# Recurrent-step gate matmuls narrowed to one copy, with separate filler matmuls added to each step

A Trainium2 kernel in raw Bass, reviewed for correctness before it was run.

## The reference

~~~python
import numpy as np
import jax
import jax.numpy as jnp
def _softmax(x, axis=-1):
    return jax.nn.softmax(x, axis=axis)
def _gelu(x):
    return jax.nn.gelu(x, approximate=True)
def _silu(x):
    return jax.nn.silu(x)
def _sigmoid(x):
    return jax.nn.sigmoid(x)
def _layernorm(x, axis=-1, eps=1e-05):
    m = jnp.mean(x, axis=axis, keepdims=True)
    v = jnp.var(x, axis=axis, keepdims=True)
    return (x - m) / jnp.sqrt(v + eps)
def _scatter_add(tgt, idx, src, axis=0):
    return tgt.at[idx].add(src)
def _segment_sum(src, seg, n):
    return jax.ops.segment_sum(src, seg, n)
kernel_name = 'mk_cond_resid_d2_seqx_r4_da0455'
def setup_inputs(seed: int=0):
    np.random.seed(seed)
    _w = jnp.asarray
    def _rec_inputs():
        import jax
        import jax.numpy as jnp
        _rk = jax.random.key(seed)
        x = -0.000125 + 0.9999 * jax.random.normal(jax.random.fold_in(_rk, 1), (2, 1024, 256), jnp.float32)
        _lenS = 1024 - jax.random.randint(jax.random.fold_in(_rk, 7), (2,), 0, max(1, 1024 // 4) + 1, jnp.int32)
        _lenS2 = 1024 - jax.random.randint(jax.random.fold_in(_rk, 8), (2,), 0, max(1, 1024 // 4) + 1, jnp.int32)
        cond_1024 = -0.00493535 + 1.00056 * jax.random.normal(jax.random.fold_in(_rk, 11), (2, 256), jnp.float32)
        return (x, cond_1024)
    x, cond_1024 = _rec_inputs()
    def _L0_cond_setup():
        import jax, jax.numpy as jnp
        import numpy as np
        import math
        N, T, D, H = (64, 128, 256, 256)
        key = jax.random.key(seed)
        k1, k2, k3, k4 = jax.random.split(key, 4)
        x = jax.random.normal(k1, (N, T, D), dtype=jnp.float32)
        h0 = jax.random.normal(k2, (N, H), dtype=jnp.float32)
        Wx = jax.random.normal(k3, (D, 4 * H), dtype=jnp.float32) / math.sqrt(D)
        Wh = jax.random.normal(k4, (H, 4 * H), dtype=jnp.float32) / math.sqrt(H)
        b = jnp.zeros((4 * H,), dtype=jnp.float32)
        return {'x': x, 'h0': h0, 'Wx': Wx, 'Wh': Wh, 'b': b}
    _L0_cond_all = _L0_cond_setup()
    _L0_cond_in = {k: v for k, v in _L0_cond_all.items() if k in ('Wx', 'Wh', 'b')}
    del _L0_cond_all
    def _L1_cond_setup():
        import jax, jax.numpy as jnp
        import numpy as np
        D_MODEL = 256
        D_FF = 1024
        N_EXPERTS = 8
        TOP_K = 2
        N_SHARED = 2
        B, T = (4, 512)
        key = jax.random.key(seed)
        ks = jax.random.split(key, 9)
        Hs = D_FF // 2
        Hr = D_FF // 4
        inp = {'x': jax.random.normal(ks[0], (B, T, D_MODEL), dtype=jnp.float32), 't_emb': jax.random.normal(ks[1], (B, D_MODEL), dtype=jnp.float32), 'W_router': 0.01 * jax.random.normal(ks[2], (N_EXPERTS, 2 * D_MODEL), dtype=jnp.float32), 'router_bias': jnp.zeros((N_EXPERTS,), dtype=jnp.float32), 's_w1': 0.02 * jax.random.normal(ks[3], (N_SHARED, Hs, D_MODEL), dtype=jnp.float32), 's_w3': 0.02 * jax.random.normal(ks[4], (N_SHARED, Hs, D_MODEL), dtype=jnp.float32), 's_w2': 0.02 * jax.random.normal(ks[5], (N_SHARED, D_MODEL, Hs), dtype=jnp.float32), 'r_w1': 0.02 * jax.random.normal(ks[6], (N_EXPERTS, Hr, D_MODEL), dtype=jnp.float32), 'r_w2': 0.02 * jax.random.normal(ks[7], (N_EXPERTS, D_MODEL, Hr), dtype=jnp.float32)}
        return inp
    _L1_cond_all = _L1_cond_setup()
    _L1_cond_in = {k: v for k, v in _L1_cond_all.items() if k in ('W_router', 'router_bias', 's_w1', 's_w3', 's_w2', 'r_w1', 'r_w2')}
    del _L1_cond_all
    return {'x': x, 'cond_1024': cond_1024, 'L0_cond_Wx': _L0_cond_in['Wx'], 'L0_cond_Wh': _L0_cond_in['Wh'], 'L0_cond_b': _L0_cond_in['b'], 'L1_cond_W_router': _L1_cond_in['W_router'], 'L1_cond_router_bias': _L1_cond_in['router_bias'], 'L1_cond_s_w1': _L1_cond_in['s_w1'], 'L1_cond_s_w3': _L1_cond_in['s_w3'], 'L1_cond_s_w2': _L1_cond_in['s_w2'], 'L1_cond_r_w1': _L1_cond_in['r_w1'], 'L1_cond_r_w2': _L1_cond_in['r_w2']}
def reference(x, cond_1024, L0_cond_Wx, L0_cond_Wh, L0_cond_b, L1_cond_W_router, L1_cond_router_bias, L1_cond_s_w1, L1_cond_s_w3, L1_cond_s_w2, L1_cond_r_w1, L1_cond_r_w2):
    import jax
    import jax.numpy as jnp
    def _L0_cond_ref(x, h0, Wx, Wh, b):
        import jax, jax.numpy as jnp
        import numpy as np
        import math
        N, T, D, H = (64, 128, 256, 256)
        Hdim = h0.shape[1]
        c0 = jnp.zeros_like(h0)
        xW = jnp.einsum('ntd,dk->tnk', x, Wx) + b
        def step(carry, xw_t):
            prev_h, prev_c = carry
            a = xw_t + prev_h @ Wh
            i = jax.nn.sigmoid(a[:, :Hdim])
            f = jax.nn.sigmoid(a[:, Hdim:2 * Hdim])
            o = jax.nn.sigmoid(a[:, 2 * Hdim:3 * Hdim])
            g = jnp.tanh(a[:, 3 * Hdim:])
            next_c = f * prev_c + i * g
            next_h = o * jnp.tanh(next_c)
            return ((next_h, next_c), next_h)
        _, hs = jax.lax.scan(step, (h0, c0), xW)
        return jnp.transpose(hs, (1, 0, 2))
    def _L1_cond_ref(x, t_emb, W_router, router_bias, s_w1, s_w3, s_w2, r_w1, r_w2):
        import jax, jax.numpy as jnp
        import numpy as np
        D_MODEL = 256
        D_FF = 1024
        N_EXPERTS = 8
        TOP_K = 2
        N_SHARED = 2
        B, T = (4, 512)
        Bn, Tn, C = x.shape
        N = Bn * Tn
        x_flat = x.reshape(N, C)
        t_flat = jnp.broadcast_to(t_emb[:, None, :], (Bn, Tn, C)).reshape(N, C)
        shared_out = jnp.zeros_like(x_flat)
        for e in range(N_SHARED):
            h = jax.nn.silu(x_flat @ s_w1[e].T) * (x_flat @ s_w3[e].T)
            shared_out = shared_out + h @ s_w2[e].T
        shared_out = shared_out / N_SHARED
        router_in = jnp.concatenate([x_flat, t_flat], axis=-1)
        s = jax.nn.sigmoid((router_in @ W_router.T).astype(jnp.float32))
        sel_scores = s + router_bias
        _, topk_idx = jax.lax.top_k(sel_scores, TOP_K)
        s_sel = jnp.take_along_axis(s, topk_idx, axis=1)
        denom = jnp.sum(s_sel, axis=1, keepdims=True)
        gates = jnp.where(denom > 1e-09, s_sel / (denom + 1e-09), 1.0 / TOP_K).astype(x.dtype)
        gates_full = jnp.sum(jax.nn.one_hot(topk_idx, N_EXPERTS, dtype=x.dtype) * gates[..., None], axis=1)
        routed_out = jnp.zeros_like(x_flat)
        for e in range(N_EXPERTS):
            h = jax.nn.gelu(x_flat @ r_w1[e].T, approximate=False)
            routed_out = routed_out + h @ r_w2[e].T * gates_full[:, e:e + 1]
        out = (shared_out + routed_out) / (N_SHARED + TOP_K)
        return out.reshape(Bn, Tn, C)
    x = x + _L0_cond_ref(x, cond_1024, L0_cond_Wx, L0_cond_Wh, L0_cond_b)
    x = x + _L1_cond_ref(x, cond_1024, L1_cond_W_router, L1_cond_router_bias, L1_cond_s_w1, L1_cond_s_w3, L1_cond_s_w2, L1_cond_r_w1, L1_cond_r_w2)
    return x
_drawn_inputs = setup_inputs
def setup_inputs(seed=0):
    import zlib
    import numpy as np
    out = dict(_drawn_inputs(seed))
    spreads = {'L0_cond_b': (0.0, 0.1), 'L1_cond_router_bias': (0.0, 0.737)}
    factors = {'cond_1024': 8.0,
     'L1_cond_W_router': 8.0,
     'L1_cond_s_w1': 8.0,
     'L1_cond_s_w3': 8.0,
     'L1_cond_s_w2': 8.0,
     'L1_cond_r_w1': 5.933,
     'L1_cond_r_w2': 5.759}
    for name, (base, spread) in spreads.items():
        noise = np.random.default_rng([zlib.crc32(name.encode()), seed]).standard_normal(out[name].shape)
        drawn = base * np.exp(spread * noise) if base else spread * noise
        out[name] = jnp.asarray(drawn.astype(out[name].dtype))
    for name, factor in factors.items():
        out[name] = (out[name] * factor).astype(out[name].dtype)
    return out
~~~

## The kernel before

This version passed the check below.

~~~python
from contextlib import ExitStack
import numpy as np
import concourse.bass as bass
from concourse import mybir
ALU = mybir.AluOpType
ACT = mybir.ActivationFunctionType
F32 = mybir.dt.float32
F16 = mybir.dt.float16
U32 = mybir.dt.uint32
AX = mybir.AxisListType
RMAX = bass.bass_isa.ReduceOp.max
P = 128
B, T, D = 2, 1024, 256
KC = D // P
H4 = 4 * D
MC = H4 // P
HC = KC * B
GATES = MC * B
G, I, F, O = range(4)
PARTS = 3
WIDE = 48
APART = 16
BESIDE = 384
LO = 2.0 ** 12
NTOK = B * T
BANK = 512
TS = 64
TT = TS * B
NT = T // TS
HS = 8
PIECES = TS // HS
NE = 8
FSH = 1024
NQ = FSH // P
HR = 256
RC = HR // P
F_OF, G_OF, I_OF, O_OF, C_OF = 1, 2, 3, 4, 5
TF_OF, TO_OF, TC_OF = 1, 2, 3
LOGITS = 1
LT = 3
UP1 = {3 * q + 2: q for q in range(NQ)}
UP3 = {3 * q + 3: q for q in range(NQ)}
SILU = {3 * q + 3: q for q in range(NQ)}
TIMES = {3 * q + 4: q for q in range(NQ)}
DOWN_SH = {3 * q + 7 if q < NQ - 1 else 3 * q + 8: q for q in range(NQ)}
SPREAD = {26: 0, 34: 1, 43: 2, 48: 3}
ROUTED = (27, 30, 35, 39, 44, 49, 53, 57)
UP_R0 = {s: e for e, s in enumerate(ROUTED)}
UP_R1 = {s + 1: e for e, s in enumerate(ROUTED)}
GATE = {s + 2: e for e, s in enumerate(ROUTED)}
DOWN_R0 = {s + 2: e for e, s in enumerate(ROUTED[1:] + (ROUTED[-1] + 2,))}
DOWN_R1 = {s + 1: e for s, e in DOWN_R0.items()}
LAST = max(DOWN_R1)
MF = MC // 2
XW_FIRST = [(1, m) for m in range(MC)] + [(n, m) for n in range(2, NT) for m in range(MF)]
TERMS = ((0, 0), (0, 1), (1, 0))
PIECES_XW = [(m, c, j) for m in range(MF, MC) for c in range(KC) for j in range(len(TERMS))]
PER = KC * len(TERMS)
XW = {0: PIECES_XW[:PER], 4: PIECES_XW[PER:2 * PER]}
XW.update({5 + i: [p] for i, p in enumerate(PIECES_XW[2 * PER:])})
XW_END = {s: p[-1][0] for s, p in XW.items() if p[-1][1:] == (KC - 1, len(TERMS) - 1)}
XMAX_N = 256
NX, NW = KC * NTOK // XMAX_N, KC * H4 // XMAX_N
MAX_OF = NX + NW
SCALES = MAX_OF + 10
HI = {SCALES + 2 + i: i for i in range(NW)}
LO_OF = {SCALES + 3 + i: i for i in range(2 * NW)}
SPLIT_HI, SPLIT_LO = 60, (61, 63)
STAGE_AT = 6
def cond_resid_kernel(nc, xT, condT, wx, wh, bT, wr, rb, sw1, sw3, sw2, rw1, rw2, eye, iota, outT):
    with ExitStack() as ctx:
        def sb(name, shape, dt=F32):
            return ctx.enter_context(nc.sbuf_tensor(name, shape, dt))
        def sem(name):
            return ctx.enter_context(nc.semaphore(name))
        def bank(name, n=1):
            return ctx.enter_context(nc.psum_tensor(name, [P, n * BANK], F32))
        gates = bank("gates", 4)
        up_sh, up_rt, acc_lg, xw_next = (bank(n) for n in ("up_sh", "up_rt", "acc_lg", "xw_next"))
        parts = [gates[:, q * BANK:q * BANK + HC * PARTS] for q in range(4)]
        gif_xw = gates.rearrange("p (q n) -> p q n", n=BANK)[:, G:O, 0:HC * PARTS].rearrange(
            "p q (c j) -> p q c j", j=PARTS)[:, :, :, PARTS - 1]
        o_xw = parts[O].rearrange("p (c j) -> p c j", j=PARTS)[:, :, PARTS - 1]
        def beside(q, n, at=BESIDE):
            return gates[:, q * BANK + at:q * BANK + at + n]
        g_sum, i_sum, f_sum = (beside(q, HC * PARTS) for q in (G, I, F))
        fac = beside(I, HC * 3, BESIDE + 32).rearrange("p (c j) -> p c j", j=3)
        tf = beside(F, HC, BESIDE + 32)
        cs = beside(O, HC * 3).rearrange("p (c j) -> p c j", j=3)
        tc = beside(O, HC, BESIDE + 32)
        xw_first = [xw_next[:, 0:TT], up_rt[:, 0:TT]]
        a1, a3 = up_sh[:, 0:TT], up_rt[:, 0:TT]
        acc = acc_lg[:, 0:KC * TT]
        logits = acc_lg[:, KC * TT:KC * TT + NE]
        gb_ps = [up_sh[:, j * TT:(j + 1) * TT] for j in range(4)]
        x_sb = sb("x_sb", [P, KC, NTOK + 2 * TT])
        xw = sb("xw", [P, (T + TS) * GATES])
        cond_sb = sb("cond_sb", [P, HC])
        wx_sb = sb("wx_sb", [P, KC, H4])
        wh_sb = sb("wh_sb", [P, KC, H4])
        wh_hi = sb("wh_hi", [P, KC, H4], F16)
        wh_lo = sb("wh_lo", [P, KC, H4], F16)
        wx_part = [sb("wx_hi", [P, KC, H4], F16), sb("wx_lo", [P, KC, H4], F16)]
        x_part = [sb("x_hi", [P, KC, TT], F16), sb("x_lo", [P, KC, TT], F16)]
        b_sb = sb("b_sb", [P, MC])
        b_twice = sb("b_twice", [P, KC])
        wr_sb = sb("wr_sb", [P, 2 * KC, NE])
        rb_sb = sb("rb_sb", [P, NE])
        sw1_sb = sb("sw1_sb", [P, KC, FSH])
        sw3_sb = sb("sw3_sb", [P, KC, FSH])
        sw2_sb = sb("sw2_sb", [P, NQ, D])
        rw1_sb = sb("rw1_sb", [P, KC, NE * HR])
        rw2_sb = sb("rw2_sb", [P, NE * RC, D])
        eye_sb = sb("eye_sb", [P, P])
        iota_sb = sb("iota_sb", [P, NE])
        wmax = sb("wmax", [P, 3])
        wtop = sb("wtop", [P, 3])
        scale = sb("scale", [P, 4, 3])
        tops, s_wh, s_wx, s_xin = scale[:, 0, :], scale[:, 3, 0:1], scale[:, 3, 1:2], scale[:, 3, 2:3]
        sc = sb("sc", [P, 6])
        unit, one_unit, half_lo, s_wh_lo, wh_g, wh_g_lo = (sc[:, j:j + 1] for j in range(6))
        xw_scale = sb("xw_scale", [P, 2])
        largest = sb("largest", [P, MAX_OF])
        first_banks = (up_sh, up_rt, xw_next, gates[:, O * BANK:(O + 1) * BANK])
        wh_times_lo = xw[:, TS * GATES:TS * GATES + KC * H4].rearrange("p (k n) -> p k n", k=KC)
        hw0 = sb("hw0", [P, GATES])
        hh = sb("hh", [P, KC, 2, B], F16)
        h_lo, h_hi = hh[:, :, 0, :], hh[:, :, 1, :]
        h32 = sb("h32", [P, 2, HS, HC])
        seeds = sb("seeds", [P, 2, HS, GATES])
        part_fac = sb("part_fac", [P, HC, PARTS])
        o_sum = sb("o_sum", [P, HC * PARTS])
        addend = sb("addend", [P, HC, 3])
        c_now = sb("c_now", [P, HC])
        to = sb("to", [P, HC])
        to1 = sb("to1", [P, HC])
        tpart = sb("tpart", [P, NE])
        cexp = sb("cexp", [P, KC, TT])
        h_part = sb("h_part", [P, 2, KC, HS * B])
        x_new = sb("x_new", [P, KC, TT])
        xt = sb("xt", [P, KC, TT])
        rt = sb("rt", [P, 10, NE])
        m8 = sb("m8", [P, 8])
        i8 = sb("i8", [P, 8], U32)
        if8 = sb("if8", [P, 8])
        den = sb("den", [P, 6])
        gfull = sb("gfull", [P, NE])
        th = sb("th", [P, TT])
        uu = sb("uu", [P, 2, TT])
        hid_sh = sb("hid_sh", [P, 2, TT])
        ge = sb("ge", [P, RC, TT])
        hid_rt = sb("hid_rt", [P, 2, RC, TT])
        osb = sb("osb", [P, KC, TT])
        s_lw, s_xw0, s_x = sem("wh_loaded"), sem("wx_loaded"), sem("x_loaded")
        s_in, s_mw = sem("router_loaded"), sem("moe_weights_loaded")
        s_scale, s_hi, s_lo = sem("scales_ready"), sem("weights_hi_ready"), sem("weights_lo_ready")
        s_xmax, s_wxs = sem("x_looked_over"), sem("wx_scale_ready")
        s_parts, s_xpart = sem("next_x_hi_ready"), sem("next_x_in_parts")
        s_link, s_own = sem("vector_setup_step"), sem("vector_step_done")
        s_setup = sem("vector_setup_done")
        s_top = sem("max_over_partitions")
        s_xwp0, s_xwc0 = sem("first_xw_product"), sem("first_xw_copied")
        s_hhi, s_hlo = sem("h_hi_ready"), sem("h_lo_ready")
        s_mul, s_sum, s_tanh = sem("f_g_i_o_multiplied"), sem("f_g_i_o_c_summed"), sem("f_o_c_tanh")
        s_scan = sem("scan_operands_ready")
        s_piece, s_staged, s_added = sem("piece_of_steps_done"), sem("piece_staged"), sem("h_added_to_x")
        s_xt = sem("tile_copied")
        s_xwp, s_xwe = sem("xw_product"), sem("xw_copied")
        s_cond = sem("cond_spread")
        s_lg, s_lc, s_lt = sem("logits"), sem("logits_clamped"), sem("logits_tanh")
        s_chain = sem("vector_router_step")
        s_gate = sem("gates_ready")
        s_up, s_up3, s_act = sem("up_for_scalar"), sem("up_w3_done"), sem("activated")
        s_hs, s_hr = sem("shared_hidden_step"), sem("routed_hidden_ready")
        s_dn = sem("mixture_summed")
        s_fin, s_st, s_free = sem("tile_finished"), sem("tile_stored"), sem("output_buffer_free")
        def wx_slice(w, i, n):
            w = w[:].rearrange("p k g -> p (k g)")
            return w[:, i * KC * H4 // n:(i + 1) * KC * H4 // n]
        def take_back(eng, s, n):
            eng.wait_ge(s, n)
            eng.sem_inc(s, -n)
        block = ctx.enter_context(nc.Block())
        @block.sync
        def _(sp):
            for dst, src in ((wh_sb[:], wh), (cond_sb[:], condT)):
                sp.dma_start(dst, src).then_inc(s_lw, 16)
            for dst, src in ((x_sb[:, :, 0:TT], xT[:, :, 0:TT]), (wx_sb[:], wx), (b_sb[:], bT)):
                sp.dma_start(dst, src).then_inc(s_xw0, 16)
            for dst, src in ((wr_sb[:], wr), (rb_sb[:], rb), (iota_sb[:], iota), (eye_sb[:], eye)):
                sp.dma_start(dst, src).then_inc(s_in, 16)
            sp.dma_start(x_sb[:, :, TT:NTOK], xT[:, :, TT:NTOK]).then_inc(s_x, 16)
            for dst, src in ((sw1_sb, sw1), (sw3_sb, sw3), (sw2_sb, sw2), (rw1_sb, rw1), (rw2_sb, rw2)):
                sp.dma_start(dst[:], src).then_inc(s_mw, 16)
            for n in range(NT):
                sp.sem_inc(s_free, 1)
                take_back(sp, s_fin, 1)
                sp.dma_start(outT[:, :, n * TT:(n + 1) * TT], osb[:]).then_inc(s_st, 16)
                take_back(sp, s_st, 16)
        @block.gpsimd
        def _(pool):
            g = nc.gpsimd
            g.memset(x_sb[:, :, NTOK:NTOK + 2 * TT], 0.0).then_inc(s_added, 1)
            g.memset(xw[:, T * GATES:(T + TS) * GATES], 0.0).then_inc(s_added, 1)
            pool.wait_ge(s_setup, 1)
            g.partition_all_reduce(wtop[:, 0:1], wmax[:, 0:1], P, RMAX).then_inc(s_top, 1)
            pool.wait_ge(s_xwc0, MC + 1)
            take_back(pool, s_added, 2)
            def stage(q, first):
                g.tensor_copy(seeds[:, q % 2, :, :].rearrange("p s g -> p (s g)"), xw[:, first]).then_inc(s_staged, 1)
            stage(0, slice(GATES, (HS + 1) * GATES))
            def piece(q, tile):
                pool.wait_ge(s_piece, 2 * q + 1)
                first = tile * (TS * GATES) + ((q + 1) * HS + 1) * GATES
                stage(q + 1, slice(first, first + HS * GATES))
                pool.wait_ge(s_piece, 2 * q + 2)
                g.tensor_tensor(h_part[:, q % 2].rearrange("p k (s b) -> p k s b", b=B),
                                h32[:, q % 2, :, :].rearrange("p s (k b) -> p k s b", b=B),
                                half_lo.rearrange("p (k s b) -> p k s b", k=1, s=1).broadcast_to([P, KC, HS, B]),
                                ALU.mult).then_inc(s_added, 1)
                pool.wait_ge(s_added, 2 * q + 1)
                g.tensor_tensor(x_new[:, :, q * HS * B:(q + 1) * HS * B], h_part[:, q % 2],
                                x_sb[:, :, tile * TT + q * HS * B:tile * TT + (q + 1) * HS * B], ALU.add).then_inc(s_added, 1)
            def finish():
                pool.wait_ge(s_added, 2 * PIECES)
                g.tensor_copy(xt[:], x_new[:]).then_inc(s_xt, 1)
                take_back(pool, s_piece, 2 * PIECES)
                take_back(pool, s_added, 2 * PIECES)
            for q in range(PIECES):
                piece(q, 0)
                if q == MAX_OF // HS:
                    pool.wait_ge(s_setup, 3)
                    g.partition_all_reduce(wtop[:, 1:3], wmax[:, 1:3], P, RMAX).then_inc(s_top, 1)
            finish()
            for it in range(1, NT):
                for q in range(PIECES):
                    piece(q, it)
                finish()
        @block.scalar
        def _(act):
            activation = nc.scalar.activation
            nc.scalar.preload_act_table(ACT.Gelu)
            act.wait_ge(s_scale, 4)
            for dst, dst_lo, src, by, by_lo in ((wh_hi[:, :, 0:D], wh_times_lo[:, :, 0:D], wh_sb[:, :, 0:D], wh_g, wh_g_lo),
                                                (wh_hi[:, :, D:H4], wh_times_lo[:, :, D:H4], wh_sb[:, :, D:H4], s_wh, s_wh_lo)):
                activation(dst, src, ACT.Identity, scale=by)
                activation(dst_lo, src, ACT.Identity, scale=by_lo).then_inc(s_hi, 1)
            def last_of(sums):
                return sums.rearrange("p (c j) -> p c j", j=PARTS)[:, :, PARTS - 1]
            def lstm(s):
                act.wait_ge(s_sum, 5 * s + F_OF)
                activation(tf, last_of(f_sum), ACT.Tanh, scale=0.5).then_inc(s_tanh, 1)
                act.wait_ge(s_sum, 5 * s + G_OF)
                activation(addend[:, :, 0:2], last_of(g_sum).rearrange("p (c o) -> p c o", o=1).broadcast_to([P, HC, 2]),
                           ACT.Tanh, scale=0.5).then_inc(s_scan, 1)
                act.wait_ge(s_sum, 5 * s + I_OF)
                activation(fac[:, :, 1], last_of(i_sum), ACT.Tanh, scale=0.5).then_inc(s_scan, 1)
                act.wait_ge(s_sum, 5 * s + O_OF)
                activation(to[:], last_of(o_sum[:]), ACT.Tanh, scale=0.5).then_inc(s_tanh, 1)
                act.wait_ge(s_sum, 5 * s + C_OF)
                activation(tc, cs[:, :, 2], ACT.Tanh, scale=0.5).then_inc(s_tanh, 1)
            def first_tile(s):
                if s < len(XW_FIRST):
                    n, m = XW_FIRST[s]
                    act.wait_ge(s_xwp, s + 1)
                    activation(xw[:, n * TS * GATES:(n + 1) * TS * GATES].rearrange("p (t g) -> p t g", g=GATES)[:, :, m * B:(m + 1) * B],
                               xw_first[s % 2].rearrange("p (t b) -> p t b", b=B), ACT.Identity,
                               bias=b_twice[:, m:m + 1] if m < KC else b_sb[:, m:m + 1], scale=2.0 if m < KC else 1.0).then_inc(s_xwe, 1)
                if s in HI:
                    if HI[s] == 0:
                        act.wait_ge(s_wxs, 1)
                    activation(wx_slice(wx_part[0], HI[s], NW), wx_slice(wx_sb, HI[s], NW), ACT.Identity, scale=s_wx).then_inc(s_hi, 1)
            def mixture(s, xw_at=None):
                if s == LT:
                    act.wait_ge(s_lc, 1)
                    activation(rt[:, 1, :], rt[:, 0, :], ACT.Tanh, scale=-1.0 / 64).then_inc(s_lt, 1)
                if s in UP1:
                    act.wait_ge(s_up, UP1[s] + 1)
                    activation(th[:], a1, ACT.Tanh, scale=0.5).then_inc(s_act, 1)
                if s in XW_END and xw_at is not None:
                    m = XW_END[s]
                    act.wait_ge(s_xwp, m - MF + 1)
                    activation(xw_at[:, :, m * B:(m + 1) * B], xw_next[:, 0:TT].rearrange("p (t b) -> p t b", b=B), ACT.Identity,
                               bias=b_sb[:, m:m + 1], scale=xw_scale[:, 0:1]).then_inc(s_xwe, 1)
                if s in UP_R1:
                    act.wait_ge(s_up, NQ + UP_R1[s] + 1)
                    activation(ge[:], up_rt[:, 0:RC * TT].rearrange("p (c t) -> p c t", c=RC), ACT.Gelu).then_inc(s_act, 1)
            def split_hi(tile):
                activation(x_part[0][:], x_sb[:, :, (tile + 2) * TT:(tile + 3) * TT], ACT.Identity, scale=s_xin).then_inc(s_parts, 1)
            for s in range(TS):
                lstm(s)
                first_tile(s)
                if s == SPLIT_HI:
                    split_hi(0)
            take_back(act, s_sum, 5 * TS)
            take_back(act, s_xwp, len(XW_FIRST))
            for it in range(1, NT):
                xw_at = xw[:, (it + 1) * (TS * GATES):(it + 2) * (TS * GATES)].rearrange("p (t g) -> p t g", g=GATES)
                for s in range(TS):
                    lstm(s)
                    mixture(s, xw_at)
                    if s == SPLIT_HI and it < NT - 1:
                        split_hi(it)
                take_back(act, s_sum, 5 * TS)
                take_back(act, s_up, NQ + NE)
                take_back(act, s_xwp, MC - MF)
                take_back(act, s_lc, 1)
            for s in range(LAST + 1):
                mixture(s)
        @block.vector
        def _(dve):
            v = nc.vector
            done = [0]
            def of_gif(columns):
                return columns.rearrange("p (q c) -> p q c", c=HC)
            def by_batch(columns):
                return columns.rearrange("p (k b) -> p k b", b=B)
            def link(ins):
                done[0] += 1
                ins.then_inc(s_link, 1)
                dve.wait_ge(s_link, done[0])
            def power(at, *more):
                link(v.tensor_scalar(scale[:, 0, at], wtop[:, at], 2.0 ** -40, None, ALU.max))
                for ins in more:
                    link(ins())
                link(v.tensor_scalar(scale[:, 1, at].bitcast(U32), scale[:, 0, at].bitcast(U32), 0x7F800000, None, ALU.bitwise_and))
                link(v.reciprocal(scale[:, 2, at], scale[:, 1, at]))
                link(v.tensor_scalar(scale[:, 3, at], scale[:, 2, at], 2.0 ** 13, None, ALU.mult))
            link(v.memset(part_fac[:], 1.0))
            link(v.memset(part_fac[:, :, 0], 0.0))
            link(v.memset(part_fac[:, :, 1], 1.0 / LO))
            link(v.memset(fac, 1.0))
            link(v.memset(fac[:, :, 0], 0.0))
            link(v.memset(c_now[:], 0.0))
            link(v.memset(half_lo, 0.5 / LO))
            link(v.memset(hh[:], 0.0))
            dve.wait_ge(s_lw, 32)
            v.tensor_reduce(wmax[:, 0:1], wh_sb[:], AX.XY, ALU.max, apply_absolute_value=True).then_inc(s_setup, 1)
            dve.wait_ge(s_xwp0, 1)
            link(v.tensor_copy(hw0[:], acc_lg[:, 0:GATES]))
            link(v.tensor_scalar(hw0[:, 0:HC], hw0[:, 0:HC], 2.0, None, ALU.mult))
            v.tensor_copy(cexp[:].rearrange("p k (t b) -> p k t b", b=B),
                          cond_sb[:].rearrange("p (k o b) -> p k o b", k=KC, o=1).broadcast_to([P, KC, TS, B])).then_inc(s_cond, 1)
            dve.wait_ge(s_top, 1)
            power(slice(0, 1))
            for dst, src, by in ((unit, s_wh, 2.0), (s_wh_lo, s_wh, LO), (wh_g, s_wh, 2.0)):
                v.tensor_scalar(dst, src, by, None, ALU.mult).then_inc(s_scale, 1)
            v.tensor_scalar(wh_g_lo, s_wh, 2.0 * LO, None, ALU.mult).then_inc(s_scale, 1)
            dve.wait_ge(s_scale, 4)
            link(v.reciprocal(one_unit, unit))
            link(v.tensor_copy(part_fac[:, :, 2], one_unit.broadcast_to([P, HC])))
            dve.wait_ge(s_xw0, 48)
            link(v.tensor_scalar(b_twice[:], b_sb[:, 0:KC], 2.0, None, ALU.mult))
            def first_xw(m):
                dve.wait_ge(s_xwp0, m + 2)
                v.tensor_scalar(xw[:, 0:TS * GATES].rearrange("p (t g) -> p t g", g=GATES)[:, :, m * B:(m + 1) * B],
                                first_banks[m % len(first_banks)][:, 0:TT].rearrange("p (t b) -> p t b", b=B),
                                b_sb[:, m:m + 1], 2.0 if m < KC else 1.0, ALU.add, ALU.mult).then_inc(s_xwc0, 1)
            for j, (lo, hi, chunks) in enumerate(((0, D, range(0, 4)), (D, H4, range(4, MC)))):
                for m in chunks:
                    first_xw(m)
                dve.wait_ge(s_hi, j + 1)
                v.scalar_tensor_tensor(wh_lo[:, :, lo:hi], wh_hi[:, :, lo:hi], -LO, wh_times_lo[:, :, lo:hi],
                                       ALU.mult, ALU.add).then_inc(s_lo, 1)
            dve.wait_ge(s_xwc0, MC)
            v.tensor_tensor(xw[:, 0:GATES], xw[:, 0:GATES], hw0[:], ALU.add).then_inc(s_xwc0, 1)
            take_back(dve, s_lg, 1)
            link(v.tensor_copy(tpart[:], logits))
            dve.wait_ge(s_xwc0, MC + 1)
            v.tensor_copy(gif_xw, of_gif(xw[:, 0:O * HC]))
            v.tensor_copy(o_xw, xw[:, O * HC:GATES]).then_inc(s_hhi, 1)
            v.memset(hw0[:], 0.0).then_inc(s_hlo, 1)
            lg, nl, e, num, dn, sg, mask, t0, t1, t2 = (rt[:, j, :] for j in range(10))
            total, guarded, inverse, weight, share, half = (den[:, j:j + 1] for j in range(6))
            def mixture(s, ch):
                def chain(ins):
                    ch[0] += 1
                    ins.then_inc(s_chain, 1)
                def chained():
                    dve.wait_ge(s_chain, ch[0])
                if s == LOGITS:
                    take_back(dve, s_lg, 1)
                    chain(v.tensor_tensor(t0, logits, tpart[:], ALU.add))
                    chained()
                    v.tensor_scalar(lg, t0, 80.0, -80.0, ALU.min, ALU.max).then_inc(s_lc, 1)
                if s == 4:
                    take_back(dve, s_lt, 1)
                    chain(v.tensor_scalar(num, nl, 1.0, None, ALU.add))
                    chain(v.tensor_scalar(dn, nl, -1.0, 1.0, ALU.mult, ALU.add))
                elif s in (5, 7, 8, 10, 11, 13, 14, 16, 17, 19, 20):
                    chained()
                if s == 5:
                    chain(v.tensor_tensor(e, num, t0, ALU.mult))
                if s in (7, 8):
                    chain(v.tensor_tensor(e, t0, t0, ALU.mult))
                if s == 10:
                    chain(v.tensor_scalar(t1, t0, 1.0, None, ALU.add))
                if s == 11:
                    chain(v.tensor_tensor(t0, sg, rb_sb[:], ALU.add))
                if s == 13:
                    chain(v.max_index(i8[:], m8[:], t0))
                if s == 14:
                    chain(v.tensor_scalar(t1, iota_sb[:], if8[:, 0:1], None, ALU.is_equal))
                if s == 16:
                    chain(v.tensor_tensor(t0, sg, mask, ALU.mult))
                if s == 17:
                    chain(v.tensor_scalar(guarded, total, 1e-9, None, ALU.add))
                    chain(v.tensor_scalar(share, total, 1e-9, 0.25, ALU.is_gt, ALU.mult))
                    chain(v.tensor_scalar(half, total, 1e-9, 0.125, ALU.is_le, ALU.mult))
                if s == 19:
                    chain(v.reciprocal(inverse, guarded))
                    chain(v.tensor_scalar(t1, mask, half, None, ALU.mult))
                if s == 20:
                    chain(v.tensor_tensor(weight, inverse, share, ALU.mult))
                if s in SILU:
                    q = SILU[s]
                    dve.wait_ge(s_act, q + 1)
                    v.scalar_tensor_tensor(uu[:, q % 2, :], th[:], 1.0, a1, ALU.add, ALU.mult).then_inc(s_hs, 1)
                if s in TIMES:
                    q = TIMES[s]
                    dve.wait_ge(s_up3, q + 1)
                    dve.wait_ge(s_hs, 2 * q + 1)
                    v.scalar_tensor_tensor(hid_sh[:, q % 2, :], uu[:, q % 2, :], 1.0 / 16, a3, ALU.mult, ALU.mult).then_inc(s_hs, 1)
                if s in GATE:
                    ex = GATE[s]
                    dve.wait_ge(s_act, NQ + ex + 1)
                    v.tensor_tensor(hid_rt[:, ex % 2, :, :], ge[:], gb_ps[ex % 4].rearrange("p (c t) -> p c t", c=1).broadcast_to(
                        [P, RC, TT]), ALU.mult).then_inc(s_hr, 1)
                if s in (4, 5, 7, 8, 10, 11, 13, 14, 16, 20):
                    chained()
                if s == 4:
                    chain(v.reciprocal(t0, dn))
                if s in (5, 7, 8):
                    chain(v.tensor_tensor(t0, e, e, ALU.mult))
                if s == 10:
                    chain(v.reciprocal(sg, t1))
                if s == 11:
                    chain(v.max(m8[:], t0))
                if s == 13:
                    chain(v.tensor_copy(if8[:], i8[:]))
                if s == 14:
                    chain(v.scalar_tensor_tensor(mask, iota_sb[:], if8[:, 1:2], t1, ALU.is_equal, ALU.add))
                if s == 16:
                    chain(v.tensor_reduce(total, t0, AX.X, ALU.add))
                if s == 20:
                    v.scalar_tensor_tensor(gfull[:], t0, weight, t1, ALU.mult, ALU.add).then_inc(s_gate, 1)
                    take_back(dve, s_chain, ch[0])
                if s == LAST - 1:
                    take_back(dve, s_act, NQ + NE)
                    take_back(dve, s_up3, NQ)
                if s == LAST:
                    take_back(dve, s_dn, 1)
                    take_back(dve, s_free, 1)
                    v.tensor_tensor(osb[:], acc.rearrange("p (k t) -> p k t", k=KC), xt[:], ALU.add).then_inc(s_fin, 1)
            def summed(dst, q):
                return v.tensor_tensor_scan(dst, part_fac[:].rearrange("p c j -> p (c j)"), parts[q], 0.0, ALU.mult, ALU.add)
            def lstm(s):
                piece, at = s // HS, s % HS
                dve.wait_ge(s_mul, 4 * s + F_OF)
                summed(f_sum, F).then_inc(s_sum, 1)
                dve.wait_ge(s_mul, 4 * s + G_OF)
                summed(g_sum, G).then_inc(s_sum, 1)
                dve.wait_ge(s_mul, 4 * s + I_OF)
                summed(i_sum, I).then_inc(s_sum, 1)
                dve.wait_ge(s_tanh, 3 * s + TF_OF)
                v.scalar_tensor_tensor(addend[:, :, 2], tf, 1.0, c_now[:], ALU.add, ALU.mult).then_inc(s_scan, 1)
                dve.wait_ge(s_mul, 4 * s + O_OF)
                summed(o_sum[:], O).then_inc(s_sum, 1)
                dve.wait_ge(s_scan, 3 * s + 3)
                v.tensor_tensor_scan(cs.rearrange("p c j -> p (c j)"), fac.rearrange("p c j -> p (c j)"),
                                     addend[:].rearrange("p c j -> p (c j)"), 0.0, ALU.mult, ALU.add).then_inc(s_sum, 1)
                if at == 0:
                    dve.wait_ge(s_staged, piece + 1)
                v.tensor_copy(gif_xw, of_gif(seeds[:, piece % 2, at, 0:O * HC]))
                dve.wait_ge(s_tanh, 3 * s + TO_OF)
                v.tensor_scalar(to1[:], to[:], 1.0, LO, ALU.add, ALU.mult).then_inc(s_own, 1)
                dve.wait_ge(s_tanh, 3 * s + TC_OF)
                v.scalar_tensor_tensor(h_hi, by_batch(to[:]), 1.0, by_batch(tc), ALU.add, ALU.mult).then_inc(s_hhi, 1)
                h_now = h32[:, piece % 2, at, :]
                dve.wait_ge(s_own, 2 * s + 1)
                v.tensor_tensor(h_now, to1[:], tc, ALU.mult).then_inc(s_own, 1)
                ins = v.tensor_scalar(c_now[:], cs[:, :, 2], 0.5, None, ALU.mult)
                if at in (STAGE_AT, HS - 1):
                    ins.then_inc(s_piece, 1)
                v.tensor_copy(o_xw, seeds[:, piece % 2, at, O * HC:GATES])
                dve.wait_ge(s_own, 2 * s + 2)
                v.scalar_tensor_tensor(h_lo, h_hi, -LO, by_batch(h_now), ALU.mult, ALU.add).then_inc(s_hlo, 1)
            def round_end():
                take_back(dve, s_mul, 4 * TS)
                take_back(dve, s_tanh, 3 * TS)
                take_back(dve, s_scan, 3 * TS)
                take_back(dve, s_own, 2 * TS)
                take_back(dve, s_staged, PIECES)
            def first_tile(s):
                if s == 0:
                    dve.wait_ge(s_x, 16)
                if s < MAX_OF:
                    k, t = divmod(s * XMAX_N, NTOK)
                    src = x_sb[:, k, t:t + XMAX_N] if s < NX else wx_slice(wx_sb, s - NX, NW)
                    v.tensor_reduce(largest[:, s:s + 1], src, AX.X, ALU.max, apply_absolute_value=True).then_inc(s_xmax, 1)
                if s == MAX_OF:
                    dve.wait_ge(s_xmax, MAX_OF)
                    v.tensor_reduce(wmax[:, 1:2], largest[:, NX:MAX_OF], AX.X, ALU.max).then_inc(s_setup, 1)
                    v.tensor_reduce(wmax[:, 2:3], largest[:, 0:NX], AX.X, ALU.max).then_inc(s_setup, 1)
                if s == SCALES:
                    dve.wait_ge(s_top, 2)
                    power(slice(1, 3), lambda: v.tensor_scalar(scale[:, 0, 2:3], scale[:, 0, 2:3], 1.0, None, ALU.add))
                if s == SCALES + 1:
                    link(v.tensor_tensor(xw_scale[:, 1:2], s_wx, s_xin, ALU.mult))
                    v.reciprocal(xw_scale[:, 0:1], xw_scale[:, 1:2]).then_inc(s_wxs, 1)
                if s in LO_OF:
                    i = LO_OF[s]
                    dve.wait_ge(s_hi, 2 + i // 2 + 1)
                    v.scalar_tensor_tensor(wx_slice(wx_part[1], i, 2 * NW), wx_slice(wx_sb, i, 2 * NW), s_wx,
                                           wx_slice(wx_part[0], i, 2 * NW), ALU.mult, ALU.subtract).then_inc(s_lo, 1)
            def split_lo(k, tile):
                dve.wait_ge(s_parts, tile + 1)
                ins = v.scalar_tensor_tensor(x_part[1][:, k, :], x_sb[:, k, (tile + 2) * TT:(tile + 3) * TT], s_xin,
                                             x_part[0][:, k, :], ALU.mult, ALU.subtract)
                if k == KC - 1:
                    ins.then_inc(s_xpart, 1)
            for s in range(TS):
                lstm(s)
                first_tile(s)
                if s in SPLIT_LO:
                    split_lo(SPLIT_LO.index(s), 0)
            round_end()
            for it in range(1, NT):
                ch = [0]
                for s in range(TS):
                    lstm(s)
                    mixture(s, ch)
                    if s in SPLIT_LO and it < NT - 1:
                        split_lo(SPLIT_LO.index(s), it)
                round_end()
            ch = [0]
            for s in range(LAST + 1):
                mixture(s, ch)
        @block.tensor
        def _(pe):
            mm = nc.tensor.matmul
            def copies(q, m, n):
                at = gates[:, q * BANK:q * BANK + n * APART].rearrange("p (r w) -> p r w", w=APART)
                return at[:, :, m * B * PARTS:(m + 1) * B * PARTS].rearrange("p r (b j) -> p r b j", j=PARTS)
            def low(q):
                n = WIDE // B
                for m in range(KC):
                    for c in range(KC):
                        mm(copies(q, m, n)[:, :, :, 0], wh_lo[:, c, (q * KC + m) * P:(q * KC + m + 1) * P],
                           hh[:, c, 1:2, :].broadcast_to([P, n, B]), start=(m == 0 and c == 0), stop=False, skip_group_check=True)
            def high(q, n):
                for m in range(KC):
                    for c in range(KC):
                        last = mm(copies(q, m, n).rearrange("p r b j -> p r j b")[:, :, 0:2, :],
                                  wh_hi[:, c, (q * KC + m) * P:(q * KC + m + 1) * P],
                                  hh[:, c, :, :].rearrange("p (r j) b -> p r j b", r=1).broadcast_to([P, n, 2, B]),
                                  start=False, stop=True, skip_group_check=True)
                return last
            def product(ps, w, at):
                for c in range(KC):
                    last = mm(ps, w[:, c, at:at + P], xt[:, c, :], start=(c == 0), stop=(c == KC - 1))
                return last
            def down(w, hid, first, last):
                for k in range(KC):
                    ins = mm(acc[:, k * TT:(k + 1) * TT], w[:, k * P:(k + 1) * P], hid, start=(first and k == 0), stop=last,
                             skip_group_check=True)
                return ins
            def mixture(s, with_xw):
                if s == LOGITS:
                    take_back(pe, s_xt, 1)
                    for c in range(KC):
                        last = mm(logits, xt[:, c, :], wr_sb[:, c, :], start=(c == 0), stop=(c == KC - 1))
                    last.then_inc(s_lg, 1)
                if s in UP1:
                    q = UP1[s]
                    if q >= 1:
                        pe.wait_ge(s_hs, 2 * q - 1)
                    product(a1, sw1_sb, q * P).then_inc(s_up, 1)
                if s in UP3:
                    q = UP3[s]
                    if q >= 1:
                        pe.wait_ge(s_hs, 2 * q)
                    product(a3, sw3_sb, q * P).then_inc(s_up3, 1)
                if s in DOWN_SH:
                    q = DOWN_SH[s]
                    pe.wait_ge(s_hs, 2 * q + 2)
                    down(sw2_sb[:, q, :], hid_sh[:, q % 2, :], q == 0, False)
                if s in SPREAD:
                    first = 2 * SPREAD[s]
                    if first == 0:
                        take_back(pe, s_gate, 1)
                        pe.wait_ge(s_hs, 2 * NQ - 1)
                    else:
                        pe.wait_ge(s_hr, max(e + 1 for e, at in enumerate(ROUTED) if at < s))
                    for ex in (first, first + 1):
                        mm(gb_ps[ex % 4], gfull[:, ex:ex + 1].broadcast_to([P, P]), eye_sb[:], start=True, stop=True)
                if s in UP_R0:
                    ex = UP_R0[s]
                    if ex >= 1:
                        pe.wait_ge(s_hr, ex)
                    else:
                        pe.wait_ge(s_hs, 2 * NQ)
                    product(up_rt[:, 0:TT], rw1_sb, ex * HR)
                if s in UP_R1:
                    ex = UP_R1[s]
                    product(up_rt[:, TT:2 * TT], rw1_sb, ex * HR + P).then_inc(s_up, 1)
                for step, half_of in ((DOWN_R0, 0), (DOWN_R1, 1)):
                    if s in step:
                        ex = step[s]
                        pe.wait_ge(s_hr, ex + 1)
                        last = down(rw2_sb[:, ex * RC + half_of, :], hid_rt[:, ex % 2, half_of, :], False, s == LAST)
                        if s == LAST:
                            last.then_inc(s_dn, 1)
                if with_xw:
                    if s == 0:
                        take_back(pe, s_xpart, 1)
                    for m, c, j in XW.get(s, []):
                        first, final = (c, j) == (0, 0), (c, j) == (KC - 1, len(TERMS) - 1)
                        if first and m > MF:
                            pe.wait_ge(s_xwe, m - MF)
                        of_w, of_x = TERMS[j]
                        last = mm(xw_next[:, 0:TT], wx_part[of_w][:, c, m * P:(m + 1) * P], x_part[of_x][:, c, :],
                                  start=first, stop=final)
                        if final:
                            last.then_inc(s_xwp, 1)
            pe.wait_ge(s_lw, 32)
            for m in range(MC):
                for c in range(KC):
                    last = mm(acc_lg[:, m * B:(m + 1) * B], wh_sb[:, c, m * P:(m + 1) * P],
                              cond_sb[:, c * B:(c + 1) * B], start=(c == 0), stop=(c == KC - 1))
            last.then_inc(s_xwp0, 1)
            pe.wait_ge(s_xw0, 48)
            for m in range(MC):
                if m >= len(first_banks):
                    pe.wait_ge(s_xwc0, m - len(first_banks) + 1)
                for c in range(KC):
                    last = mm(first_banks[m % len(first_banks)][:, 0:TT], wx_sb[:, c, m * P:(m + 1) * P], x_sb[:, c, 0:TT],
                              start=(c == 0), stop=(c == KC - 1))
                last.then_inc(s_xwp0, 1)
            pe.wait_ge(s_in, 16 * 4)
            pe.wait_ge(s_cond, 1)
            for c in range(KC):
                last = mm(logits, cexp[:, c, :], wr_sb[:, KC + c, :], start=(c == 0), stop=(c == KC - 1))
            last.then_inc(s_lg, 1)
            def lstm(s):
                pe.wait_ge(s_hhi, s + 1)
                low(F)
                low(G)
                low(I)
                pe.wait_ge(s_hlo, s + 1)
                high(F, 1).then_inc(s_mul, 1)
                high(G, WIDE // B // 2).then_inc(s_mul, 1)
                high(I, 1).then_inc(s_mul, 1)
                low(O)
                high(O, WIDE // B // 2).then_inc(s_mul, 1)
            def first_tile(s):
                if s < len(XW_FIRST):
                    n, m = XW_FIRST[s]
                    if s >= 2:
                        pe.wait_ge(s_xwe, s - 1)
                    for c in range(KC):
                        last = mm(xw_first[s % 2], wx_sb[:, c, m * P:(m + 1) * P], x_sb[:, c, n * TT:(n + 1) * TT],
                                  start=(c == 0), stop=(c == KC - 1))
                    last.then_inc(s_xwp, 1)
            pe.wait_ge(s_lo, 2)
            for s in range(TS):
                lstm(s)
                if s == 0:
                    pe.wait_ge(s_x, 16)
                first_tile(s)
            take_back(pe, s_hhi, TS)
            take_back(pe, s_hlo, TS)
            take_back(pe, s_xwe, len(XW_FIRST))
            pe.wait_ge(s_mw, 16 * 5)
            pe.wait_ge(s_lo, 2 + len(LO_OF))
            for it in range(1, NT):
                for s in range(TS):
                    lstm(s)
                    mixture(s, True)
                take_back(pe, s_hhi, TS)
                take_back(pe, s_hlo, TS)
                take_back(pe, s_xwe, MC - MF)
                take_back(pe, s_hs, 2 * NQ)
                take_back(pe, s_hr, NE)
            for s in range(LAST + 1):
                mixture(s, False)
def kernel(x, cond_1024, L0_cond_Wx, L0_cond_Wh, L0_cond_b, L1_cond_W_router, L1_cond_router_bias,
           L1_cond_s_w1, L1_cond_s_w3, L1_cond_s_w2, L1_cond_r_w1, L1_cond_r_w2):
    import concourse.bacc as bacc
    from concourse.bass_utils import run_bass_kernel_spmd
    def rows(a):
        a = np.asarray(a)
        return np.ascontiguousarray(a.reshape(a.shape[0] // P, P, -1).transpose(1, 0, 2))
    def gate_order(a):
        a = np.asarray(a)
        return np.concatenate([a[..., 3 * D:], a[..., :3 * D]], axis=-1)
    s_w1, s_w3, s_w2, r_w1, r_w2 = (np.asarray(a) for a in (L1_cond_s_w1, L1_cond_s_w3, L1_cond_s_w2, L1_cond_r_w1, L1_cond_r_w2))
    arrays = {
        "xT": rows(np.asarray(x).transpose(2, 1, 0).reshape(D, NTOK)),
        "condT": rows(np.asarray(cond_1024).T).reshape(P, HC),
        "wx": rows(gate_order(L0_cond_Wx)),
        "wh": rows(gate_order(L0_cond_Wh)),
        "bT": np.ascontiguousarray(gate_order(L0_cond_b).reshape(MC, P).T),
        "wr": rows(np.asarray(L1_cond_W_router).T),
        "rb": np.ascontiguousarray(np.broadcast_to(np.asarray(L1_cond_router_bias), (P, NE))),
        "sw1": rows(s_w1.reshape(FSH, D).T),
        "sw3": rows(s_w3.reshape(FSH, D).T),
        "sw2": rows(s_w2.transpose(0, 2, 1).reshape(FSH, D)),
        "rw1": rows(r_w1.reshape(NE * HR, D).T),
        "rw2": rows(r_w2.transpose(0, 2, 1).reshape(NE * HR, D)),
        "eye": np.eye(P, dtype=np.float32),
        "iota": np.ascontiguousarray(np.broadcast_to(np.arange(NE, dtype=np.float32), (P, NE))),
    }
    nc = bacc.Bacc("TRN2", target_bir_lowering=False, num_devices=1)
    args = [nc.dram_tensor(n, a.shape, mybir.dt.from_np(a.dtype), kind="ExternalInput").ap() for n, a in arrays.items()]
    args.append(nc.dram_tensor("outT", (P, KC, NTOK), F32, kind="ExternalOutput").ap())
    cond_resid_kernel(nc, *args)
    r = run_bass_kernel_spmd(nc, [arrays], core_ids=[0])
    got = r.results[0]["outT"]
    return np.ascontiguousarray(got.transpose(1, 0, 2).reshape(D, T, B).transpose(2, 1, 0))
~~~

## The change

The earlier version kept the tensor engine busy by computing many unused copies of each step's gate products, which also lengthened the recurrence's critical path. This version computes every gate product once, in the twelve columns that the vector engine reads. The activity that keeps the array clock up moves into `fill()`: six 128-column matmuls per step, issued after the step's real work into unused columns 384 to 511 of the `acc_lg` bank. Fillers are left out around the steps where that bank's logits and mixture sum are handed over.

~~~diff
--- before.py
+++ after.py
@@ -17,10 +17,9 @@
 HC = KC * B
 GATES = MC * B
 G, I, F, O = range(4)
 PARTS = 3
-WIDE = 48
-APART = 16
+FILL = 6
 BESIDE = 384
 LO = 2.0 ** 12
 NTOK = B * T
 BANK = 512
@@ -538,25 +537,25 @@
                 mixture(s, ch)
         @block.tensor
         def _(pe):
             mm = nc.tensor.matmul
-            def copies(q, m, n):
-                at = gates[:, q * BANK:q * BANK + n * APART].rearrange("p (r w) -> p r w", w=APART)
-                return at[:, :, m * B * PARTS:(m + 1) * B * PARTS].rearrange("p r (b j) -> p r b j", j=PARTS)
+            def columns(q, m):
+                return parts[q][:, m * B * PARTS:(m + 1) * B * PARTS].rearrange("p (b j) -> p b j", j=PARTS)
             def low(q):
-                n = WIDE // B
                 for m in range(KC):
                     for c in range(KC):
-                        mm(copies(q, m, n)[:, :, :, 0], wh_lo[:, c, (q * KC + m) * P:(q * KC + m + 1) * P],
-                           hh[:, c, 1:2, :].broadcast_to([P, n, B]), start=(m == 0 and c == 0), stop=False, skip_group_check=True)
-            def high(q, n):
+                        mm(columns(q, m)[:, :, 0], wh_lo[:, c, (q * KC + m) * P:(q * KC + m + 1) * P], hh[:, c, 1, :],
+                           start=(m == 0 and c == 0), stop=False, skip_group_check=True)
+            def high(q):
                 for m in range(KC):
                     for c in range(KC):
-                        last = mm(copies(q, m, n).rearrange("p r b j -> p r j b")[:, :, 0:2, :],
-                                  wh_hi[:, c, (q * KC + m) * P:(q * KC + m + 1) * P],
-                                  hh[:, c, :, :].rearrange("p (r j) b -> p r j b", r=1).broadcast_to([P, n, 2, B]),
-                                  start=False, stop=True, skip_group_check=True)
+                        last = mm(columns(q, m)[:, :, 0:2].rearrange("p b j -> p j b"), wh_hi[:, c, (q * KC + m) * P:(q * KC + m + 1) * P],
+                                  hh[:, c, :, :], start=False, stop=True, skip_group_check=True)
                 return last
+            def fill():
+                for j in range(FILL):
+                    mm(acc_lg[:, BESIDE:BANK], wh_hi[:, 0, j * P:(j + 1) * P], wh_hi[:, 1, 0:BANK - BESIDE], start=False, stop=True,
+                       skip_group_check=True)
             def product(ps, w, at):
                 for c in range(KC):
                     last = mm(ps, w[:, c, at:at + P], xt[:, c, :], start=(c == 0), stop=(c == KC - 1))
                 return last
@@ -647,13 +646,13 @@
                 low(F)
                 low(G)
                 low(I)
                 pe.wait_ge(s_hlo, s + 1)
-                high(F, 1).then_inc(s_mul, 1)
-                high(G, WIDE // B // 2).then_inc(s_mul, 1)
-                high(I, 1).then_inc(s_mul, 1)
+                high(F).then_inc(s_mul, 1)
+                high(G).then_inc(s_mul, 1)
+                high(I).then_inc(s_mul, 1)
                 low(O)
-                high(O, WIDE // B // 2).then_inc(s_mul, 1)
+                high(O).then_inc(s_mul, 1)
             def first_tile(s):
                 if s < len(XW_FIRST):
                     n, m = XW_FIRST[s]
                     if s >= 2:
@@ -667,8 +666,9 @@
                 lstm(s)
                 if s == 0:
                     pe.wait_ge(s_x, 16)
                 first_tile(s)
+                fill()
             take_back(pe, s_hhi, TS)
             take_back(pe, s_hlo, TS)
             take_back(pe, s_xwe, len(XW_FIRST))
             pe.wait_ge(s_mw, 16 * 5)
@@ -676,8 +676,10 @@
             for it in range(1, NT):
                 for s in range(TS):
                     lstm(s)
                     mixture(s, True)
+                    if s not in (LOGITS, LOGITS + 1, LAST):
+                        fill()
                 take_back(pe, s_hhi, TS)
                 take_back(pe, s_hlo, TS)
                 take_back(pe, s_xwe, MC - MF)
                 take_back(pe, s_hs, 2 * NQ)
~~~

## The check

The check is the build for the chip, then a run in the instruction-level simulator with its race detector on. The run must end, and the outputs must be finite and agree with the reference within bounds. The ways it can end:

A. it passes
B. a data race: two accesses to the same memory (SBUF, PSUM or DRAM) that nothing orders, a PSUM bank conflict among them
C. a semaphore race: a wait that different increments can meet, or an increment or clear that is not ordered with a wait and can change what the wait sees
D. deadlock or hang: instructions wait on each other for ever, whether the build finds the cycle, the simulator stops, or the run times out
E. NaN or inf turns up in an output or on the way
F. wrong values: finite, but they differ from the reference by more than the check allows
G. a read of memory that was never written or still holds another tile's data, or an access out of bounds
H. the build refuses the kernel: no space, an operand or instruction that the hardware rules do not allow, or a check of the builder such as low-precision accumulation
I. the chip stops the program with an error

## The review, before the run

**Narrowed products.** `columns(q, m)` selects six columns of `parts[q]`, viewed as [P, B, 3].
- `low` writes j=0 from `hh[:, c, 1, :]`, shape [P, 2] on both sides.
- `high` writes j=0:2, permuted to [P, 2, B], from `hh[:, c, :, :]`, also [P, 2, B]. j=0 gets h_lo and j=1 gets h_hi, as in the old first copy.
- The only `start=True` per bank is m=0, c=0 of `low`. It clears the bank's bits, so the first write of m=1 and of j=1 overwrites and c=1 adds.
- The seed in j=2 is VectorE data and no matmul addresses it.
- Nothing reads the dropped copies in columns 16 to 383, and `WIDE` and `APART` have no remaining use.

**Semaphores.** `s_mul` still gets four increments per step against `4 * s + ...`. `fill` neither increments nor waits, so no count changes and no deadlock appears.

**Fill operands and numerics.** `wh_hi[:, 0, 0:768]` and `wh_hi[:, 1, 0:128]` are in bounds and complete before `pe.wait_ge(s_lo, 2)` passes. The output is 128 columns in one bank. `start=False` leaves the bits of `acc` (0:256) and `logits` (256:264) alone. The earlier start matmuls in `acc_lg` cleared columns 384:512, so the first fill overwrites rather than adding to NaN. Entries stay below 2^15, so accumulated sums stay far from fp32 overflow. Nobody reads those columns.

**Who else uses the `acc_lg` bank.** Disjoint columns do not make it safe: the Trainium skill's PSUM page says two engines on one bank and quadrant collide even at different addresses. The kernel orders by bank elsewhere. The `SPREAD` at step 34 waits on `s_hr` although `gb_ps[2:4]` is disjoint from what is being read. VectorE reads `acc_lg` at these points:
- `hw0` and `tpart` are copied before the first `s_hhi`, so the whole first tile's fills are ordered.
- Logits are read in VectorE `mixture(1)`. PE `lstm(2)` waits `s_hhi >= 3` and `s_hlo >= 3`, both raised in VectorE `lstm(1)`, before that read. Step 2 is therefore unordered, and it is skipped. PE `lstm(3)` waits on VectorE `lstm(2)`, which follows `chained()`, so step 3 is safe.
- `acc` is read in `mixture(62)`, because `DOWN_R1` ends at key 62 and LAST = 62: `v.tensor_tensor(osb[:], acc.rearrange(...), xt[:], ALU.add).then_inc(s_fin, 1)`.

**The doubtful place: step 63.** TS is 64, so one step follows LAST. PE `lstm(63)` waits `s_hhi >= 64` and `s_hlo >= 64`. One increment comes before the loop, so the 64th comes from VectorE `lstm(62)`, which precedes VectorE `mixture(62)`. PE `mixture(63)` has no entry in any schedule table and so no wait. `fill()` then runs, since 63 is not in `(LOGITS, LOGITS + 1, LAST)`.

VectorE's read needs `s_dn`, which PE raised at step 62. It reports completion only through `s_fin`, which SP consumes. No path leads from that read to the fill at step 63. The logits handover excludes two steps for exactly this reason, while the `acc` handover excludes one. LAST + 1 is missing, and this recurs in every `it` from 1.

By step 0 of the next tile, PE has waited on VectorE `lstm(63)`, so that fill is ordered. The final drain issues no fills.

**Timing.** After `s_hlo`, PE has about 20 small matmuls to run before the fill, against a VectorE read of roughly 0.4 µs. The two may not overlap in a given run. A detector that requires an ordering still objects; one that needs byte overlap or real simultaneity might not, which is the main route to a pass.

**Least trust:** `if s not in (LOGITS, LOGITS + 1, LAST): fill()` at s = 63.

Chances: A 19%, B 72%, C 1%, D 1%, E 1%, F 2%, G 1%, H 2%, I 1%.

Forecast: B

## The result

The version failed with a data race.

~~~text
PsumBankConflict: PSUM bank conflict (core 0): PE WRITE(acc_lg) and the earlier DVE READ(acc_lg) both use PSUM bank 6, partitions 0-31, and nothing orders them: the earlier instruction is DVE instruction #1794 and engine PE is only synchronized with DVE instructions through #1793. Two engines may not access one 2048-byte PSUM bank within the same 32-partition quadrant at the same time, reads included and whether or not their bytes overlap (here partitions 0-127 on DVE and 0-127 on PE): the bank is one single-ported RAM per partition and the hardware does not arbitrate. On trn2 the NEFF runs to completion and NRT reports TRAINIUM_NC_ERROR_TYPE_PSUM_COLLISION (NRT_EXEC_COMPLETED_WITH_ERR, code 1004), a colliding read can return corrupted data and a colliding Activation or DVE write is mostly dropped; measured for every pairing of a PE write, an Activation read or write and a DVE read or write in one block, clean across quadrants and across banks. Order the two with a semaphore wait, or put them on different banks. (neuron-cc's scheduler fences such pairs, in a pass concourse does not run; Tile serializes the accesses to each PSUM bank.)
Prior Instruction I-15451 : DVE TensorTensor out=[dt.float32@osb_set:[[256, 128], [1, 256]]] in=[dt.float32@acc_lg_set:[[512, 128], [1, 256]], dt.float32@xt_set:[[256, 128], [1, 256]]] op=AluOpType.add  update:S[tile_finished]++1
Current Instruction I-43759 :  PE Matmult out=[dt.float32@acc_lg_set+384:[[512, 128], [1, 128]]] in=[dt.float16@wh_hi_set+1024:[[2048, 128], [1, 128]], dt.float16@wh_hi_set:[[2048, 128], [1, 128]]] start_tensor_calc=False stop_tensor_calc=True tile_size=(128, 128) tile_position=(0, 0) 
~~~

## The repair

A later version passed the same check. Against the failing version:

~~~diff
--- before.py
+++ after.py
@@ -677,7 +677,7 @@
                 for s in range(TS):
                     lstm(s)
                     mixture(s, True)
-                    if s not in (LOGITS, LOGITS + 1, LAST):
+                    if s not in (LOGITS, LOGITS + 1, LAST, LAST + 1):
                         fill()
                 take_back(pe, s_hhi, TS)
                 take_back(pe, s_hlo, TS)
~~~

## Why

**The fault.** The change adds `fill()`, six matmuls whose output is `acc_lg[:, BESIDE:BANK]`, columns 384 to 511. In the tiles with `it` from 1 it guards them with `if s not in (LOGITS, LOGITS + 1, LAST):`. The columns are unused, but the bank is not: `acc` is columns 0 to 255 of the same tensor. VectorE reads it in `mixture(LAST)` with `v.tensor_tensor(osb[:], acc.rearrange("p (k t) -> p k t", k=KC), xt[:], ALU.add).then_inc(s_fin, 1)`.

LAST is 62. `ROUTED[-1] + 2` is 59, so the largest key of `DOWN_R0` is 61 and that of `DOWN_R1` is 62. TS is 64, so PE still has step 63 to run in the same tile.

**The order of events.**
1. PE raises `s_dn` on its last `down` in `mixture(62)`. The guard skips the filler of that step.
2. PE `lstm(63)` waits for `s_hhi` and `s_hlo` to reach 64. One unit of each is carried into the tile, so the 64th comes from VectorE `lstm(62)`.
3. In VectorE's program, `lstm(62)` ends with the `h_lo` instruction that raises `s_hlo`. The read of `acc` follows it, in `mixture(62)`.
4. PE `mixture(63)` finds no entry in its tables and does not wait. `fill()` then runs.

The read signals only `s_fin`, which SP consumes. PE therefore knows of VectorE exactly up to the instruction before the read. The tool says the same: the read is #1794 and PE "is only synchronized with DVE instructions through #1793".

The operands agree too. The earlier instruction is an add of 256 columns of `acc_lg` and `xt` that updates `tile_finished`. The later one writes `acc_lg_set+384`, 128 wide, from `wh_hi_set` and `wh_hi_set+1024`, which is the j = 0 filler. Bank 6 is `acc_lg`, after four banks of `gates`, then `up_sh` and `up_rt`.

**The repair.** The one changed line adds `LAST + 1` to the exclusions, so no filler is issued at step 63. The next filler comes after `lstm(0)` of the following tile. There, `take_back(pe, s_hhi, TS)` and the wait for 1 require the increment of VectorE `lstm(63)`, which follows the read in program order. After the last tile there is no filler, because the closing loop calls only `mixture(s, False)`.

This is a cure. The unordered access is gone and an existing wait orders the next one. It matches the logits handover, which already skips two steps, `LOGITS` and `LOGITS + 1`.

**What has nothing to do with it.** The narrowed `low` and `high`, `columns`, the removal of `WIDE` and `APART`, and the fillers in the first tile are unchanged in the version that passed.

**The tile.** The message does not name it, but its number fits one: counting VectorE's compute instructions in the code from 1, without waits and semaphore updates, the read in the tile with `it` = 1 is the 1794th and the `h_lo` instruction of `lstm(62)` is the 1793rd. The code has the same pair in every tile with `it` from 1.

**Not settled.** Nothing shown tells whether the two accesses would meet in time, or what the fillers do for speed.

## On a chip

It could do harm: the Trainium skill's page "PSUM — Partial Sum Buffer" says that a TensorE write and a VectorE read in one bank and quadrant at the same time collide even on disjoint columns, that the run then ends with status 1004, and that the read can return wrong data. Here those data would go straight into `osb` and the output. Whether the two accesses overlap in time on a chip is not shown; PE runs 20 small matmuls between the `s_hlo` wait and the filler, and that is a matter of timing, not an ordering.

## The review in hindsight

The review was right in letter, line and step. What decided it was treating the bank, not the columns, as the thing to be ordered, and then asking which VectorE instruction raises the 64th `s_hhi` and `s_hlo`: "the 64th comes from VectorE `lstm(62)`, which precedes VectorE `mixture(62)`". Comparing the two handovers confirmed it, since the logits one skips two steps and the `acc` one only skipped one.

Its 19% for a pass rested mainly on not knowing whether the detector needs overlapping bytes or real simultaneity. The message answers the first: the rule applies "reads included and whether or not their bytes overlap". It objects because "nothing orders them". No flaw in the reasoning shows up against the result.

## What to carry to other kernels

When a change adds matmuls into spare columns of a PSUM bank, list every other engine's access to that bank and order the new writes against each one; disjoint columns do not help. Where a write is merely skipped around a handover, find the first later wait that covers the other engine's read, and skip every step before it. If one engine waits on a step's semaphore that the other raises before its own read in that step, the skip must cover the next step as well, unless another wait orders that step's write after the read.
